# A change to a kernel

A Trainium2 kernel in raw Bass. Each change is traced through the code before it is run; then its result is given, and at the end why.

## The inputs

The reference program's inputs, by name, type and shape:

~~~text
x: float32 [1250, 768]
src: int32 [41250]
dst: int32 [41250]
L0_gnn_W1: float32 [768, 768]
L0_gnn_att_src1: float32 [768]
L0_gnn_att_dst1: float32 [768]
L0_gnn_b1: float32 [768]
L0_gnn_W2: float32 [768, 768]
L0_gnn_att_src2: float32 [768]
L0_gnn_att_dst2: float32 [768]
L0_gnn_b2: float32 [768]
L0_mix_Wq: float32 [768, 768]
L0_mix_bq: float32 [768]
L0_mix_Wk: float32 [768, 768]
L0_mix_bk: float32 [768]
L0_mix_Wv: float32 [768, 768]
L0_mix_bv: float32 [768]
L0_mix_Wo: float32 [768, 768]
L0_mix_bo: float32 [768]
L0_mix_projection_matrix: float32 [12, 64, 64]
L0_ffn_Wg: float32 [768, 4]
L0_ffn_bg: float32 [4]
L0_ffn_W1: float32 [4, 768, 384]
L0_ffn_b1: float32 [4, 384]
L0_ffn_W2: float32 [4, 384, 768]
L0_ffn_b2: float32 [4, 768]
~~~

## The kernel

This version passes the check below. Parts that the changes do not touch are left out, as marked.

~~~python
import numpy as np
import concourse.bass as bass
from concourse import mybir
from contextlib import ExitStack
F32 = mybir.dt.float32
BF16 = mybir.dt.bfloat16
F16 = mybir.dt.float16
I32 = mybir.dt.int32
U16 = mybir.dt.uint16
ALU = mybir.AluOpType
ACT = mybir.ActivationFunctionType
AX_X = mybir.AxisListType.X
ds = bass.ds
P = 128
N = 1250
D = 768
E = 41250
R = 125
T = N // R
K = D // P
HALF = D // 2
# ... lines 22 to 32 left out
G = N // GD
# ... lines 34 to 42 left out
NB = G // BG
BS = BG * WC
# ... lines 45 to 51 stand in the diff
    with ctx:
        def sb(name, shape, dt=F32):
            return ctx.enter_context(nc.sbuf_tensor(name, shape, dt))[:]
        stage_sems = []
        def sem(name):
            stage_sems.append(nc.alloc_semaphore(name))
            return stage_sems[-1]
        def clear_sems():
            nc.clear_and_free_semaphores(stage_sems)
            nc.all_engine_barrier()
            stage_sems.clear()
# ... lines 63 to 65 left out
        xn_d = dram("xn_d", [N, D])
        xT_d = dram("xT_d", [T, P, K * R])
        mT_d = dram("mT_d", [T, P, K * R])
        x2_d = dram("x2_d", [N, D])
        xa_d = dram("xa_d", [N, D])
        x1_d = dram("x1_d", [N, D])
        xl_d = dram("xl_d", [N, D])
# ... lines 73 to 76 left out
        ones = sb("ones", [P, P])
        tri = sb("tri", [R, R])
        def cut(at, *shape, dt=F32):
            n = int(np.prod(shape))
            words = n if dt in (F32, I32) else (n + 1) // 2
            a = mem[:, at:at + words]
            if dt != F32:
                a = a.bitcast(dt)[:, 0:n]
            if len(shape) == 2:
                a = a.rearrange("p (a b) -> p a b", b=shape[1])
            if len(shape) == 3:
                a = a.rearrange("p (a b c) -> p a b c", b=shape[1], c=shape[2])
            return a
        ps = ctx.enter_context(nc.psum_tensor("ps", [P, 8, 512], F32))[:]
        AT_X, AT_C, AT_W1, AT_V, AT_WQ, AT_WK, AT_S = 0, 7680, 13930, 18538, 26278, 30886, 35506
        x_all = cut(AT_X, T, D)
# ... lines 93 to 111 left out
        vcol = sb("vcol", [P, K, 2])
        key_n = sb("key_n", [P, 1])
        unseen = sb("unseen", [P, 1], I32)
        es, ed, es_n, ed_n = (sb(n, [P, T]) for n in ("es", "ed", "es_next", "ed_next"))
# ... lines 116 to 123 left out
        def project(lhs, w, bank, rows=slice(0, R), more=0):
            for a in range(2):
                for k in range(K):
                    last = nc.tensor.matmul(ps[:R, bank + a, 0:HALF + a * more], lhs[:, k, rows], w[:, k, a * HALF:(a + 1) * HALF + a * more],
                                            start=(k == 0), stop=(k == K - 1))
            return last
# ... lines 130 to 133 left out
        def halves(ap):
            return ap.rearrange("p (a n) -> p a n", a=2)
# ... lines 136 to 175 left out
        gate = sem("gate")
        with nc.Block() as block:
            @block.sync
            def _(sp):
# ... lines 180 to 199 left out
            def _(pool):
# ... lines 201 to 238 left out
            def _(act):
# ... lines 240 to 291 left out
            def _(dve):
# ... lines 293 to 393 left out
            def _(pe):
# ... lines 395 to 441 left out
                for m in range(2):
# ... lines 443 to 449 left out
                    if m == 0:
                        pe.wait_ge(w_keys, 4)
                        for n, keys in enumerate((w_lo, w_key)):
# ... lines 453 to 455 left out
                                    last = nc.tensor.transpose(ps[:, 4 + n, at:at + GH], keys[h][:R, c * P:(c + 1) * P], ident[:R, :R])
                        last.then_inc(k_T, 1)
# ... lines 458 to 465 stand in the diff
        hot_key = [cut(AT_S + 2 * D + 2 * K * R + 3750 + 500 * i, KEYS, BS, dt=F16) for i in range(3)]
        top = [sb(f"top{u}", [P, NH]) for u in range(2)]
# ... lines 468 to 472 left out
        with nc.Block() as block:
            @block.sync
            def _(sp):
                with sp.Fori(0, T // 2) as i:
                    for u in range(2):
                        sp.wait_ge(k_mm, i * 2 + (u + 1))
                        sp.dma_start(xTb[u], xT_d[ds(i * 2 + u, 1), :, :]).then_inc(xTld[u], 16)
                with sp.Fori(0, T) as i:
                    sp.dma_start(x_all[:R, ds(i, 1), :].rearrange("p o n -> p (o n)"), xn_d[ds(i * R, R), :]).then_inc(x_back, 16)
                sp.wait_ge(x_back, 16 * T)
            @block.scalar
            def _(act):
                act.sem_inc(adj_ev, 2)
                with act.Fori(0, T // 2) as i:
                    def count_batches(batches):
                        for b in batches:
                            act.wait_ge(adj, i * 5 + (b + 3))
                            o = counts[:R, :, ds(i * (5 * BG * GD) + b * BG * GD, BG * GD)].rearrange("p t j -> p j t")
                            nc.scalar.activation(o, ps[:R, 6 + b % 2, 0:BG * KEYS].rearrange("p (j t) -> p j t", t=T),
                                                 ACT.Copy).then_inc(adj_ev, 1)
                    def exp_k(u):
                        act.wait_ge(k_s, i * 2 + (u + 1))
                        nc.scalar.activation(kt[u][:R], kt[u][:R], ACT.Exp).then_inc(k_e, 1)
                    count_batches(range(0, 2))
                    exp_k(0)
                    count_batches(range(2, 4))
                    exp_k(1)
                    count_batches(range(4, 5))
            @block.vector
            def _(dve):
                dve.sem_inc(k_b, 2)
                dve.sem_inc(esd, 4)
                with dve.Fori(0, T // 2) as i:
                    def shift_k(u):
# ... lines 507 to 509 left out
                        nc.vector.tensor_tensor(halves(kt[u][:R]), ps[:R, 2 * u:2 * u + 2, 0:HALF], halves(bk_row[:R]), ALU.add).then_inc(k_b, 1)
# ... lines 511 to 531 left out
            def _(pe):
# ... lines 533 to 538 left out
                with pe.Fori(0, T // 2) as i:
                    def project_k(u):
# ... lines 541 to 543 left out
                        project(xTb[u], WkP, 2 * u, more=2).then_inc(k_mm, 1)
# ... lines 545 to 553 left out
                    def add_kv(u):
                        pe.wait_ge(k_e, i * 2 + (u + 1))
                        for k in range(K):
                            last = nc.tensor.matmul(ps[:, 4 + k // 3, k % 3 * KV:k % 3 * KV + KV], kt[u][:R, k * P:(k + 1) * P],
                                                    v_all[:R, ds(i * 2 + u, 1), k * KV:(k + 1) * KV].rearrange("p o n -> p (o n)"),
# ... lines 559 to 562 left out
                    project_k(1)
                    count_batches(range(2, 3))
# ... lines 565 to 572 stand in the diff
        none_of = cut(AT_S + 4 * EP + N // 2, R, dt=F16)
        src_hot = [cut(AT_S + 4 * EP + N // 2 + R * (1 + u), R, dt=F16) for u in range(2)]
        dst_hot = [cut(AT_S + 4 * EP + N // 2 * (2 + u) + R * 3, N, dt=F16) for u in range(2)]
# ... lines 576 to 578 left out
        with nc.Block() as block:
            @block.sync
            def _(sp):
                left = sp.value_load(unseen[0:1, 0:1], min_val=0, max_val=E)
                with sp.If(left != 0):
                    sp.dma_start(esrc_i[:R], src.rearrange("(p n) -> p n", p=R)).then_inc(e_ld, 16)
                    sp.dma_start(edst_i[:R], dst.rearrange("(p n) -> p n", p=R)).then_inc(e_ld, 16)
                sp.nop()
            @block.gpsimd
            def _(pool):
                left = pool.value_load(unseen[0:1, 0:1], min_val=0, max_val=E)
                with pool.If(left != 0):
                    nc.gpsimd.iota(node_no, [[1, N]], base=0, channel_multiplier=0, allow_small_or_imprecise_dtypes=True).then_inc(e_no, 1)
                    nc.gpsimd.memset(none_of, 0.0).then_inc(e_no, 1)
                pool.nop()
            @block.scalar
            def _(act):
                left = act.value_load(unseen[0:1, 0:1], min_val=0, max_val=E)
                with act.If(left != 0):
                    with act.Fori(0, T) as t:
                        act.wait_ge(e_all, t + 1)
                        for src_ap, cols in ((ps[:R, 0:2, 0:500], slice(0, 1000)), (ps[:R, 2:3, 0:250], slice(1000, N))):
                            to = counts[:R, ds(t, 1), cols].rearrange("p o n -> p (o n)")
                            nc.scalar.activation(to.rearrange("p (a n) -> p a n", a=src_ap.shape[1]), src_ap, ACT.Copy).then_inc(e_out, 1)
                act.nop()
            @block.vector
            def _(dve):
# ... lines 606 to 628 left out
            def _(pe):
# ... lines 630 to 655 left out
        W2_s = W1_s
# ... lines 657 to 662 left out
        B = T // 2
# ... lines 664 to 666 left out
        def in_banks(bank, rows=R):
# ... lines 668 to 670 left out
        class Gat:
            def __init__(self, l, es, ed):
# ... lines 673 to 689 left out
                self.y_rd = sem(f"y_ready_l{l}")
                self.o_mm = sem(f"product_in_psum_l{l}")
                self.o_rd = sem(f"product_read_l{l}")
            def rows_pe(self, pe, n, bank):
                pe.wait_ge(self.diag_ready, n + 1)
                for s, (a, b) in enumerate(SPLIT):
                    last = nc.tensor.matmul(ps[:R, bank + s, 0:b - a], ones[:R, :R], diag[n % 2][:R, a:b], start=True, stop=True)
                last.then_inc(self.row_in_psum, 1)
            def rows_act(self, act, banks):
                for n, (row, bank) in enumerate(zip((row_s, row_1), banks)):
# ... lines 700 to 712 stand in the diff
                    nc.vector.scalar_tensor_tensor(like(row_2[:R, cols], cols), like(row_1[:R, cols], cols), NEG_SLOPE, src_ap,
                                                   ALU.mult, ALU.subtract).then_inc(self.rows_ready, 1)
                for src_ap, cols in in_banks(bank):
                    nc.vector.tensor_tensor(like(row_1[:R, cols], cols), like(row_1[:R, cols], cols), src_ap, ALU.subtract).then_inc(self.rows_ready, 1)
                dve.wait_ge(self.rows_ready, 4)
            def score_act(self, act, b):
                for j in range(T):
# ... lines 720 to 722 left out
                    nc.scalar.activation(e2_buf[j % 4][:R], row_2[:R, ds(b * (2 * R), 2 * R)], ACT.Identity,
# ... lines 724 to 726 left out
            def score_dve(self, dve, b):
                dve.wait_ge(self.att_ready, b + 1)
                for j in range(T):
# ... lines 730 to 732 left out
                    nc.vector.scalar_tensor_tensor(e_buf[:R, j, :], row_1[:R, ds(b * (2 * R), 2 * R)], self.es[:R, j:j + 1], e2_buf[j % 4][:R],
                                                   ALU.add, ALU.max).then_inc(self.score_ready, 1)
            def att_dve(self, dve, b):
                dve.wait_ge(self.score_exp, b + 1)
                dve.wait_ge(self.y_mm, b * 3 + 3)
                nc.vector.scalar_tensor_tensor(att[:R], e_buf[:R], 1.0, counts[:R, :, ds(b * (2 * R), 2 * R)], ALU.min, ALU.mult).then_inc(self.att_ready, 1)
# ... lines 739 to 776 left out
            def act_all(self, act, tail):
                act.sem_inc(self.y_rd, 3)
                def body(b, more):
                    if more:
                        self.score_act(act, b + 1)
                    for n in range(3):
# ... lines 783 to 785 left out
                        nc.scalar.activation(yb[:, 2 * n:2 * n + 2, :].rearrange("p k n -> p (k n)"), ps[:, n, 0:4 * R], ACT.Copy).then_inc(self.y_rd, 1)
# ... lines 787 to 792 left out
            def pe_all(self, pe, w):
                pe.sem_inc(self.o_mm, 2)
                with pe.Fori(0, B) as b:
                    pe.wait_ge(self.att_ready, b + 2)
                    for n in range(3):
                        pe.wait_ge(self.y_rd, b * 3 + (n + 1))
# ... lines 799 to 805 left out
                    for u in range(2):
                        last = nc.tensor.matmul(ps[:R, 3, u:u + 1], z_part[:R, u * R:(u + 1) * R], ones[:R, 0:1], start=True, stop=True)
                    last.then_inc(self.z_mm, 1)
                    for u in range(2):
                        pe.wait_ge(self.o_rd, b * 2 + (u + 1))
                        for a in range(2):
                            for k in range(K):
                                if u == 0 and a == 0 and k % 2 == 0:
                                    pe.wait_ge(self.y_rd, b * 3 + (4 + k // 2))
                                last = nc.tensor.matmul(ps[:R, 4 + 2 * u + a, 0:HALF], yb[:, k, u * R:(u + 1) * R], w[:, k, a * HALF:(a + 1) * HALF],
                                                        start=(k == 0), stop=(k == K - 1))
                        last.then_inc(self.o_mm, 1)
        clear_sems()
        gate = sem("gate_queries")
        Wo_s = cut(AT_V, K, D)
        xTc = [cut(AT_V + K * D + K * R * u, K, R) for u in range(2)]
        qt = [cut(AT_V + K * D + 2 * K * R + D * u, D) for u in range(2)]
        vrow = cut(37136, 2, D)
# ... lines 824 to 826 left out
        kvT = cut(37136 + 5 * D, K, P)
        mTs = [cut(37136 + 6 * D + K * R * u, K, R) for u in range(2)]
        ksum_row = cut(43244, D)
# ... lines 830 to 836 stand in the diff
        kcol = sb("kcol", [P, K])
        g1 = Gat(1, es, ed)
        wold, bld3 = sem("wo_loaded"), sem("row_biases_loaded")
        kv_z, kv_rd, kv_T, kv_Tc, cnt_l = sem("kvb_zeroed"), sem("kvb_ready"), sem("kv_transposed"), sem("kvT_ready"), sem("loops_counted")
        cd, c_mm, c_row = sem("column_on_diagonal"), sem("column_row_in_psum"), sem("column_row_ready")
        xTcld = [sem(f"xTc_loaded{u}") for u in range(2)]
        mT_st = [sem(f"mT_stored{u}") for u in range(2)]
        q_mm, q_b, q_x, q_s, q_e, q_n = sem("q_in_psum"), sem("q_biased"), sem("q_max"), sem("q_shifted"), sem("q_exp"), sem("q_norm_step")
        q_rd, q_T, q_Tc = sem("q_ready"), sem("q_transposed"), sem("mT_ready")
        pn_cp = sem("penalty_kept")
        prs, pn_mm, pn_ev = sem("presence_ready"), sem("penalty_in_psum"), sem("penalty_stored")
        M_mm, M_rd = sem("m_in_psum"), sem("m_ready")
        PIECES = [(0, 4), (4, 8), (8, 10)]
        with nc.Block() as block:
            @block.sync
            def _(sp):
                for u in range(2):
                    sp.dma_start(xTc[u], xT_d[u]).then_inc(xTcld[u], 16)
                sp.dma_start(Wo_s, Wo.rearrange("(k p) n -> p k n", p=P)).then_inc(wold, 16)
                with sp.Fori(1, T // 2) as i:
                    for u in range(2):
                        sp.wait_ge(q_mm, i * 2 + (u + 1))
                        sp.dma_start(xTc[u], xT_d[ds(i * 2 + u, 1), :, :]).then_inc(xTcld[u], 16)
            @block.gpsimd
            def _(pool):
                nc.gpsimd.memset(kvb, 0.0).then_inc(kv_z, 1)
                pool.sem_inc(pn_cp, 2)
                with pool.Fori(0, T // 2) as i:
                    for u in range(2):
                        pool.wait_ge(pn_ev, i * 6 + (3 * u + 5))
                        nc.gpsimd.tensor_copy(penalty[:R, ds(i * 2 + u, 1), :].rearrange("p o n -> p (o n)"), pen_u[u][:R]).then_inc(pn_cp, 1)
            @block.scalar
            def _(act):
                act.dma_start(b1_row, b1.partition_broadcast(P)).then_inc(bld3, 16)
                act.dma_start(bb_row, b2.partition_broadcast(P)).then_inc(bld3, 16)
# ... lines 872 to 879 stand in the diff
                    act.sem_inc(mT_st[u], 16)
                def penalties(i, u):
                    for n, (a, b) in enumerate(PIECES):
                        act.wait_ge(pn_mm, i * 6 + (3 * u + n + 7))
                        if n == 0:
                            act.wait_ge(g1.best_found, i * 2 + (u + 1))
                            act.wait_ge(pn_cp, i * 2 + (u + 1))
                        nc.scalar.activation(pen_u[u][:R, a * R:b * R], ps[:R, 6 + (3 * u + n) % 2, 0:(b - a) * R], ACT.Identity, scale=HIDE, bias=hide[:R]).then_inc(pn_ev, 1)
                def store_mT(n, u):
                    act.wait_ge(q_T, n * 2 + (u + 3))
                    act.wait_ge(mT_st[u], n * 16 + 16)
                    nc.scalar.activation(mTs[u].rearrange("p (a k) n -> p a k n", a=2), chunk3(ps[:, 4:6], R), ACT.Copy).then_inc(q_Tc, 1)
                    act.wait_ge(q_Tc, n * 2 + (u + 2))
                    act.dma_start(mT_d[ds(n * 2 + u, 1), :, :], mTs[u]).then_inc(mT_st[u], 16)
# ... lines 894 to 902 left out
                    nc.scalar.activation(qt[1][:R], qt[1][:R], ACT.Exp).then_inc(q_e, 1)
                with act.Fori(0, 1) as i:
# ... lines 905 to 920 stand in the diff
            @block.vector
            def _(dve):
                spread_diagonal(es, diag[0]).then_inc(g1.diag_ready, 1)
# ... lines 924 to 932 left out
                spread_diagonal(ed, diag[1]).then_inc(g1.diag_ready, 1)
                def column_on_diagonal(col):
# ... lines 935 to 940 stand in the diff
                dve.wait_ge(cnt_l, T)
                dve.sem_inc(q_b, 2)
# ... lines 943 to 948 stand in the diff
                    for u in range(2):
                        t1 = i * 2 + (u + 1)
                        dve.wait_ge(pn_mm, i * 6 + (3 * u + 3))
                        nc.vector.tensor_scalar(pres[u][:R], counts[:R, :, ds(i * (2 * R) + u * R, R)], 1.0, None, ALU.min).then_inc(prs, 1)
                        dve.wait_ge(q_mm, t1 + 2)
                        dve.wait_ge(q_T, t1)
                        nc.vector.tensor_tensor(halves(qt[u][:R]), ps[:R, 2 * u:2 * u + 2, 0:HALF], halves(bq_row[:R]), ALU.add).then_inc(q_b, 1)
# ... lines 956 to 960 left out
                        dve.wait_ge(pn_ev, i * 6 + (3 * u + 5))
                        dve.sem_inc(gate, 1)
                        nc.vector.tensor_tensor_reduce(out=row_2[:R], in0=pen_u[u][:R], in1=row_s[:R],
                                                       scale=1.0, scalar=-3e38, op0=ALU.add, op1=ALU.max, accum_out=best_u[u][:R]).then_inc(g1.best_found, 1)
                        dve.wait_ge(q_e, t1)
                        nc.vector.tensor_tensor(tmp[:R], qt[u][:R], ksum_row[:R], ALU.mult).then_inc(q_n, 1)
                        dve.wait_ge(q_n, i * 8 + (4 * u + 1))
                        nc.vector.tensor_reduce(nrm[u][:R], tmp[:R].rearrange("p (h m) -> p h m", m=HD), AX_X, ALU.add).then_inc(q_n, 1)
                        dve.wait_ge(g1.best_found, t1 + 2)
                        nc.vector.tensor_copy(best[:R, ds(i * 2 + u, 1)], best_u[u][:R]).then_inc(g1.m_step, 1)
                        dve.wait_ge(q_n, i * 8 + (4 * u + 2))
                        nc.vector.tensor_scalar(rn[u][:R], nrm[u][:R], MIX_EPS, None, ALU.add).then_inc(q_n, 1)
                        dve.wait_ge(q_n, i * 8 + (4 * u + 3))
                        nc.vector.reciprocal(rr[u][:R], rn[u][:R]).then_inc(q_n, 1)
# ... lines 975 to 986 stand in the diff
            @block.tensor
            def _(pe):
                g1.rows_pe(pe, 0, 0)
                pe.wait_ge(kv_rd, 6)
                g1.rows_pe(pe, 1, 5)
                for k in range(K):
                    last = nc.tensor.transpose(ps[:, 3 + k // 3, k % 3 * P:k % 3 * P + P], kvb[:, k, :], ident)
                last.then_inc(kv_T, 1)
# ... lines 995 to 1006 stand in the diff
                def project_q(i, u):
                    pe.wait_ge(xTcld[u], i * 16 + 16)
                    pe.wait_ge(q_b, i * 2 + (u + 1))
                    project(xTc[u], WqP, 2 * u).then_inc(q_mm, 1)
                def transpose_presence(i, u):
                    pe.wait_ge(prs, i * 2 + (u + 1))
                    for n, (a, b) in enumerate(PIECES):
                        pe.wait_ge(pn_ev, i * 6 + (3 * u + n + 1))
# ... lines 1015 to 1018 left out
                def transpose_q(n, u):
                    pe.wait_ge(q_rd, n * 2 + (u + 1))
                    pe.wait_ge(q_Tc, n * 2 + (u + 1))
                    transposes(qt[u], 4).then_inc(q_T, 1)
# ... lines 1023 to 1031 left out
                    body(i, True)
                with pe.Fori(1, T // 2) as i:
# ... lines 1034 to 1064 stand in the diff
                    act.sem_inc(x2_st[u], 16)
                def relu(b, u):
                    act.wait_ge(g1.o_rd, b * 2 + (u + 3))
                    nc.scalar.activation(x2s[u][:R], x2s[u][:R], ACT.Relu).then_inc(o_r, 1)
                    act.wait_ge(o_r, b * 2 + (u + 1))
                    act.dma_start(x2_d[ds(b * (2 * R) + u * R, R), :], x2s[u][:R]).then_inc(x2_st[u], 16)
                g1.act_all(act, relu)
                for u in range(2):
                    act.wait_ge(x2_st[u], 16 * (B + 1))
            @block.vector
            def _(dve):
                dve.sem_inc(esd4, 1)
                def finish(b, u):
                    dve.wait_ge(x2_st[u], b * 16 + 16)
                    nc.vector.scalar_tensor_tensor(halves(x2s[u][:R]), ps[:R, 4 + 2 * u:6 + 2 * u, 0:HALF], rz[:R, u:u + 1], halves(b1_row[:R]),
                                                   ALU.mult, ALU.add).then_inc(g1.o_rd, 1)
                    dve.wait_ge(o_r, b * 2 + (u + 1))
                    for n in range(2):
                        dve.wait_ge(esd4, b * 4 + (2 * u + n + 1))
                        nc.vector.tensor_tensor_reduce(out=junk4[:R], in0=x2s[u][:R], in1=vrow[:R, n, :], scale=1.0, scalar=0.0,
                                                       op0=ALU.mult, op1=ALU.add, accum_out=esed[:R, n:n + 1]).then_inc(esd4, 1)
                    dve.wait_ge(esd4, b * 4 + (2 * u + 3))
                    for to, n in ((es_n, 0), (ed_n, 1)):
                        nc.vector.tensor_copy(to[:R, ds(b * 2 + u, 1)], esed[:R, n:n + 1]).then_inc(es4, 1)
                    dve.wait_ge(es4, b * 4 + (2 * u + 2))
                g1.dve_all(dve, finish)
# ... lines 1091 to 1142 stand in the diff
                nc.vector.tensor_tensor(bb_row[:R], bb_row[:R], bo_row[:R], ALU.add).then_inc(bsum, 1)
                dve.wait_ge(bsum, 1)
                def add(lo, hi):
# ... lines 1146 to 1153 stand in the diff
                dve.wait_ge(g2.row_copied, 2)
                dve.wait_ge(g2.row_in_psum, 2)
                for t in range(T):
# ... lines 1157 to 1177 stand in the diff
                mix(1, FIRST)
# ... lines 1179 to 1186 stand in the diff
        x6 = [cut(AT_S + D * (4 + u), D) for u in range(2)]
        xl = [cut(AT_S + D * (6 + u), D) for u in range(2)]
        junk6 = cut(AT_S + D * 8, D)
        fb1_row = cut(AT_S + D * 9, NEXP * FH)
# ... lines 1191 to 1197 stand in the diff
        xl_st = [sem(f"xl_stored{u}") for u in range(2)]
        l_st, l_mv, l_ve, l_rs, xl_rd, lg_s, lg_c = (sem("ln6_stats"), sem("ln6_mean_var"), sem("ln6_var_eps"), sem("ln6_rstd"),
                                                     sem("xl_ready"), sem("logit_step"), sem("logits_copied"))
        with nc.Block() as block:
            @block.sync
            def _(sp):
                sp.dma_start(wg_row, wgT_d.rearrange("(o e) d -> o e d", o=1).to_broadcast([P, NEXP, D])).then_inc(wgld, 16)
                sp.dma_start(bg_row, bg.partition_broadcast(P)).then_inc(wgld, 16)
                for u in range(2):
                    sp.wait_ge(xa_st[u], 16 * (T // 2 + 1))
                with sp.Fori(0, B) as i:
                    for u in range(2):
                        sp.wait_ge(x1_st[u], i * 16 + 16)
                        sp.sem_inc(sp_gate, 1)
                        sp.wait_ge(xl_rd, i * 2 + (u + 1))
                        sp.sem_inc(sp_gate, 1)
                        sp.dma_start(x6[u][:R], xa_d[ds(i * (2 * R) + u * R, R), :]).then_inc(xald[u], 16)
            @block.gpsimd
            def _(pool):
                with pool.Fori(0, B) as i:
                    for u in range(2):
                        t1 = i * 2 + (u + 1)
                        pool.wait_ge(l_mv, t1)
                        nc.gpsimd.tensor_tensor(veps[u][:R], mv[u][:R, 1:2], eps[:R], ALU.add).then_inc(l_ve, 1)
                        pool.wait_ge(l_ve, t1)
                        nc.gpsimd.tensor_tensor(rstd[u][:R], veps[u][:R], mhalf[:R], ALU.pow).then_inc(l_rs, 1)
            @block.scalar
            def _(act):
# ... lines 1226 to 1231 left out
                def store(b, u):
                    act.wait_ge(g2.o_rd, b * 2 + (u + 3))
                    act.dma_start(x1_d[ds(b * (2 * R) + u * R, R), :], x6[u][:R]).then_inc(x1_st[u], 16)
                    act.wait_ge(xl_rd, b * 2 + (u + 3))
                    act.dma_start(xl_d[ds(b * (2 * R) + u * R, R), :], xl[u][:R]).then_inc(xl_st[u], 16)
                g2.act_all(act, store)
                for u in range(2):
                    act.wait_ge(x1_st[u], 16 * (B + 1))
                    act.wait_ge(xl_st[u], 16 * (B + 1))
                act.wait_ge(f1ld, 16 * (NEXP + 1))
            @block.vector
            def _(dve):
# ... lines 1244 to 1246 left out
                def finish(b, u):
                    t1 = b * 2 + (u + 1)
                    dve.wait_ge(xald[u], b * 16 + 16)
                    nc.vector.scalar_tensor_tensor(halves(x6[u][:R]), ps[:R, 4 + 2 * u:6 + 2 * u, 0:HALF], rz[:R, u:u + 1], halves(x6[u][:R]),
                                                   ALU.mult, ALU.add).then_inc(g2.o_rd, 1)
                    dve.wait_ge(g2.o_rd, t1 + 2)
                    for a in range(2):
                        nc.vector.bn_stats(stats[u][:R, a, :], x6[u][:R, a * HALF:(a + 1) * HALF]).then_inc(l_st, 1)
                    dve.wait_ge(l_st, b * 4 + (2 * u + 2))
                    dve.sem_inc(gate, 1)
# ... lines 1257 to 1270 left out
                    nc.vector.tensor_tensor(logits[:R, ds(b * 2 + u, 1), :].rearrange("p o e -> p (o e)"), lg[:R], bg_row[:R], ALU.add).then_inc(lg_c, 1)
                g2.dve_all(dve, finish)
            @block.tensor
            def _(pe):
# ... lines 1275 to 1282 stand in the diff
            return cut(at[0] - int(np.prod(shape)), *shape, dt=dt)
        lmax, slot_f, slot_t, tile_f, within = (small(T) for _ in range(5))
        eq, oh, pos = (small(T, NEXP) for _ in range(3))
# ... lines 1286 to 1313 left out
        with nc.Block() as block:
            @block.sync
            def _(sp):
                for e in range(NEXP):
                    sp.dma_start(F2_l[:, :, e * D:(e + 1) * D], F2[e].rearrange("(k p) f -> p k f", p=P)).then_inc(f2ld, 16)
                sp.dma_start(fb2_row, fb2.rearrange("(o e) d -> o (e d)", o=1).to_broadcast([P, NEXP * D])).then_inc(f2ld, 16)
            @block.gpsimd
            def _(pool):
                for to, pattern, base, by_row in ((tile_no, [[1, EXPERT_TILES]], 0, 0), (lane, [[1, P]], 0, 0), (node_f, [[R, T]], 1, 1),
                                                  (past_node, [[P, EXPERT_TILES]], N + 1, 1)):
                    nc.gpsimd.iota(to, pattern, base=base, channel_multiplier=by_row, allow_small_or_imprecise_dtypes=True).then_inc(rt_c, 1)
# ... lines 1325 to 1351 left out
            def _(act):
# ... lines 1353 to 1383 left out
            def _(dve):
# ... lines 1385 to 1448 left out
            def _(pe):
# ... lines 1450 to 1474 left out
                def body(i, us, more):
# ... lines 1476 to 1491 left out
                    for u in us:
                        pe.wait_ge(h_c, i * 2 + (u + 1))
                        if u in more:
                            pe.wait_ge(t_c, i * 2 + (u + 3))
                        pe.wait_ge(f2ld, 16 * (NEXP + 1))
                        for a in range(2):
                            for k in range(KF):
                                last = nc.tensor.matmul(ps[:, 2 * u + a, 0:HALF], hT[u][:, k, :], F2_l[:, k, ds(who[u] * D + a * HALF, HALF)],
# ... lines 1500 to 1512 left out
_INS = ["x", "src", "dst", "L0_gnn_W1", "L0_gnn_att_src1", "L0_gnn_att_dst1", "L0_gnn_b1", "L0_gnn_W2", "L0_gnn_att_src2",
# ... lines 1514 to 1523 stand in the diff
    nc = bacc.Bacc("TRN2", target_bir_lowering=False, num_devices=1)
    arrays = {n: np.ascontiguousarray(inputs[n]) for n in _INS}
    program(nc, arrays)
    r = run_bass_kernel_spmd(nc, [arrays], core_ids=[0])
    return r.results[0]["out"]
~~~

## The check

Each version is built for the chip and then run in the instruction-level simulator with its race detector on. The run must end, and the outputs must be finite and agree with the reference within bounds. A version can fail by a data race, a semaphore race, a deadlock, NaN or inf, wrong values, a read of memory that it has not written, or a refusal by the build. The simulator fills memory that was never written with NaN and refuses most reads of bytes that still belong to an earlier tile.

## Change 1, to the kernel above

~~~diff
--- before.py
+++ after.py
@@ -45,7 +45,7 @@
 KEYS = GD * T
 SPLIT = [(0, 500), (500, 1000), (1000, 1250)]
 EXPERT_TILES = (N + NEXP * (P - 1)) // P
-def gps_layer(nc, ins, out, stages=99):
+def gps_layer(nc, ins, out):
     (x, src, dst, W1, as1, ad1, b1, W2, as2, ad2, b2, Wq, bq, Wk, bk, Wv, bv, Wo, bo, proj,
      Wg, bg, F1, fb1, F2, fb2) = ins
     ctx = ExitStack()
@@ -458,8 +458,6 @@
                 pe.wait_ge(f_FE, 2 * K + 2)
                 pe.wait_ge(u_st, 3)
                 nc.tensor.matmul(ps[:, 3, 2:3], ones, key_n, start=True, stop=True).then_inc(u_mm1, 1)
-        if stages == 1:
-            return
         xTb = [cut(AT_S + 2 * D + K * R * u, K, R) for u in range(2)]
         kt = [cut(AT_S + D * u, D) for u in range(2)]
         hot_lo = [cut(AT_S + 2 * D + 2 * K * R + 1250 * i, R, BS, dt=F16) for i in range(3)]
@@ -565,8 +563,6 @@
                     add_kv(0)
                     count_batches(range(3, 5))
                     add_kv(1)
-        if stages == 2:
-            return
         esrc_i, edst_i = (cut(AT_S + EP * n, EP, dt=I32) for n in range(2))
         esrc_f, edst_f = (cut(AT_S + EP * (2 + n), EP) for n in range(2))
         node_no = cut(AT_S + 4 * EP, N, dt=F16)
@@ -700,13 +696,14 @@
                     act.wait_ge(self.row_in_psum, n + 1)
                     for src_ap, cols in in_banks(bank):
                         nc.scalar.activation(like(row[:R, cols], cols), src_ap, ACT.Copy).then_inc(self.row_copied, 1)
-            def shift_dve(self, dve, bank, m0):
+            def shift_dve(self, dve, m0):
                 nc.vector.tensor_scalar(es02[:R], self.es[:R], NEG_SLOPE, None, ALU.mult).then_inc(self.m_step, 1)
                 nc.vector.tensor_tensor(m_sum[:R], best[:R], self.ed[:R], ALU.add).then_inc(self.m_step, 1)
                 dve.wait_ge(self.m_step, m0 + 2)
                 nc.vector.scalar_tensor_tensor(m_col[:R], m_sum[:R], NEG_SLOPE, m_sum[:R], ALU.mult, ALU.max).then_inc(self.m_step, 1)
                 dve.wait_ge(self.m_step, m0 + 3)
                 spread_diagonal(m_col, diag[0]).then_inc(self.diag_ready, 1)
+            def shift_rows_dve(self, dve, bank):
                 dve.wait_ge(self.row_in_psum, 3)
                 dve.wait_ge(self.row_copied, 4)
                 for src_ap, cols in in_banks(bank):
@@ -830,7 +827,7 @@
         tmp = cut(44012, D)
         M_s = WqP
         pres = [cut(46210 + N * 3 + N // 2 * u, T, R, dt=BF16) for u in range(2)]
-        pen_u = [cut(37136 + N // 2 * u, N, dt=BF16) for u in range(2)]
+        pen_u = [cut((44780, 37136 + 4 * D)[u], N, dt=BF16) for u in range(2)]
         nrm = [sb(f"nrm{u}", [P, NH]) for u in range(2)]
         rn = [sb(f"rn{u}", [P, NH]) for u in range(2)]
         rr = [sb(f"rr{u}", [P, NH]) for u in range(2)]
@@ -872,8 +869,9 @@
                 g1.rows_act(act, (0, 5))
                 act.wait_ge(kv_T, 1)
                 nc.scalar.activation(kvT.rearrange("p (a k) n -> p a k n", a=2), chunk3(ps[:, 3:5], P), ACT.Copy).then_inc(kv_Tc, 1)
-                act.wait_ge(c_mm, 1)
-                nc.scalar.activation(halves(ksum_row), ps[:, 0:2, 0:HALF], ACT.Copy).then_inc(c_row, 1)
+                for n, to in enumerate((ksum_row, vrow[:, 0, :], vrow[:, 1, :])):
+                    act.wait_ge(c_mm, n + 1)
+                    nc.scalar.activation(halves(to), ps[:, 2 * (n % 2):2 * (n % 2) + 2, 0:HALF], ACT.Copy).then_inc(c_row, 1)
                 act.sem_inc(q_Tc, 1)
                 act.sem_inc(pn_ev, 2)
                 for u in range(2):
@@ -905,16 +903,16 @@
                     body(i, True)
                 with act.Fori(1, T // 2) as i:
                     body(i, False)
+                def copy_M(ks):
+                    for k in ks:
+                        act.wait_ge(M_mm, k + 1)
+                        nc.scalar.activation(halves(M_s[:, k, :]), ps[:, 2 * (k % 2):2 * (k % 2) + 2, 0:HALF], ACT.Copy).then_inc(M_rd, 1)
+                copy_M(range(0, 3))
                 with act.Fori(T // 2 - 1, T // 2) as n:
                     store_mT(n, 1)
-                for k in range(K):
-                    act.wait_ge(M_mm, k + 1)
-                    nc.scalar.activation(halves(M_s[:, k, :]), ps[:, 2 * (k % 2):2 * (k % 2) + 2, 0:HALF], ACT.Copy).then_inc(M_rd, 1)
+                copy_M(range(3, K))
                 act.wait_ge(pn_cp, T + 2)
                 g1.first_act(act)
-                for v in range(2):
-                    act.wait_ge(c_mm, v + 2)
-                    nc.scalar.activation(halves(vrow[:, v, :]), ps[:, 0:2, 0:HALF], ACT.Copy).then_inc(c_row, 1)
                 for u in range(2):
                     act.wait_ge(mT_st[u], 16 * (T // 2 + 1))
                 act.wait_ge(bld3, 32)
@@ -935,6 +933,9 @@
                     return nc.vector.tensor_tensor(tmp.rearrange("p (k n) -> p k n", n=P), ident.unsqueeze(1).to_broadcast([P, K, P]),
                                                    col.unsqueeze(2).to_broadcast([P, K, P]), ALU.mult)
                 column_on_diagonal(kcol).then_inc(cd, 1)
+                for v in range(2):
+                    dve.wait_ge(c_mm, v + 1)
+                    column_on_diagonal(vcol[:, :, v]).then_inc(cd, 1)
                 for t in range(T):
                     own = counts[:R, t, t * R:(t + 1) * R]
                     nc.vector.tensor_tensor(own, own, ident[:R, :R], ALU.add).then_inc(cnt_l, 1)
@@ -943,6 +944,7 @@
                 dve.sem_inc(q_T, 2)
                 dve.sem_inc(g1.best_found, 2)
                 dve.wait_ge(c_row, 1)
+                dve.wait_ge(c_mm, 3)
                 dve.wait_ge(g1.row_in_psum, 2)
                 dve.wait_ge(g1.row_copied, 2)
                 with dve.Fori(0, T // 2) as i:
@@ -975,12 +977,8 @@
                         dve.wait_ge(q_n, i * 8 + (4 * u + 4))
                         nc.vector.tensor_tensor(heads, heads, rr[u][:R].unsqueeze(2).to_broadcast([R, NH, HD]), ALU.mult).then_inc(q_rd, 1)
                 dve.wait_ge(g1.m_step, T)
-                g1.shift_dve(dve, 5, T)
-                dve.wait_ge(q_n, 4 * T)
-                for v in range(2):
-                    if v:
-                        dve.wait_ge(c_mm, v + 1)
-                    column_on_diagonal(vcol[:, :, v]).then_inc(cd, 1)
+                g1.shift_dve(dve, T)
+                g1.shift_rows_dve(dve, 5)
                 dve.wait_ge(q_T, T + 2)
                 dve.wait_ge(M_mm, K)
                 g1.first_dve(dve)
@@ -995,12 +993,15 @@
                 def column_row(n):
                     pe.wait_ge(cd, n + 1)
                     for a in range(2):
-                        last = nc.tensor.matmul(ps[:, a, 0:HALF], ones, tmp[:, a * HALF:(a + 1) * HALF], start=True, stop=True)
+                        last = nc.tensor.matmul(ps[:, 2 * (n % 2) + a, 0:HALF], ones, tmp[:, a * HALF:(a + 1) * HALF], start=True, stop=True)
                     last.then_inc(c_mm, 1)
                 pe.wait_ge(g1.row_copied, 2)
                 column_row(0)
+                pe.wait_ge(kv_Tc, 1)
+                column_row(1)
                 pe.wait_ge(c_row, 1)
-                pe.wait_ge(kv_Tc, 1)
+                column_row(2)
+                pe.wait_ge(c_row, 3)
                 pe.wait_ge(g1.row_copied, 4)
                 pe.sem_inc(q_mm, 2)
                 pe.sem_inc(pn_mm, 6)
@@ -1034,31 +1035,47 @@
                     body(i, False)
                 pe.wait_ge(q_b, T + 2)
                 pe.wait_ge(wold, 16)
-                for k in range(K):
-                    if k == 2:
-                        with pe.Fori(T // 2 - 1, T // 2) as n:
-                            transpose_q(n, 1)
-                    if k >= 2:
-                        pe.wait_ge(M_rd, k - 1)
-                    for a in range(2):
-                        last = nc.tensor.matmul(ps[:, 2 * (k % 2) + a, 0:HALF], kvT[:, k, :], Wo_s[:, k, a * HALF:(a + 1) * HALF], start=True, stop=True)
-                    last.then_inc(M_mm, 1)
+                def mixer_weights(ks):
+                    for k in ks:
+                        if k >= 2:
+                            pe.wait_ge(M_rd, k - 1)
+                        for a in range(2):
+                            last = nc.tensor.matmul(ps[:, 2 * (k % 2) + a, 0:HALF], kvT[:, k, :], Wo_s[:, k, a * HALF:(a + 1) * HALF], start=True, stop=True)
+                        last.then_inc(M_mm, 1)
+                mixer_weights(range(0, 3))
+                with pe.Fori(T // 2 - 1, T // 2) as n:
+                    transpose_q(n, 1)
+                pe.wait_ge(pn_ev, 3 * T + 2)
                 pe.wait_ge(q_Tc, T + 1)
-                pe.wait_ge(pn_ev, 3 * T + 2)
                 g1.rows_pe(pe, 2, 5)
-                pe.wait_ge(M_rd, K)
-                for v in range(2):
-                    if v:
-                        pe.wait_ge(c_row, v + 1)
-                    column_row(v + 1)
-        if stages == 3:
-            return
+                mixer_weights(range(3, K))
+        mTe = [cut(42512 + K * R * u, K, R) for u in range(2)]
+        xa = [cut(40208 + D * u, D) for u in range(2)]
+        xe = [cut(37136 + D * (1 + u), D) for u in range(2)]
+        bo_row = cut(37136, D)
+        g2 = Gat(2, es_n, ed_n)
+        sp_gate = sem("sp_gate")
+        bold, bsum = sem("bo_loaded"), sem("biases_added")
+        x2_back, w2ld, wgt = sem("x2_back"), sem("w2_loaded"), sem("wg_transposed")
+        mld = [sem(f"mT_loaded{u}") for u in range(2)]
+        x5ld = [sem(f"x5_loaded{u}") for u in range(2)]
+        xa_st = [sem(f"xa_stored{u}") for u in range(2)]
+        m_mm, m_a, m_b = sem("mix_in_psum"), sem("mix_added"), sem("bias_added")
+        FIRST = 3
+        def mix_tile(pe, i, u):
+            pe.wait_ge(mld[u], i * 16 + 16)
+            pe.wait_ge(m_a, i * 2 + (u + 1))
+            project(mTe[u], M_s, (0, 3)[u]).then_inc(m_mm, 1)
         x2s = [cut(40208 + D * u, D) for u in range(2)]
         junk4 = cut(41744, D)
         esed = sb("esed", [P, 2])
         x2_st = [sem(f"x2_stored{u}") for u in range(2)]
         o_r, esd4, es4 = sem("x2_relu"), sem("es4_step"), sem("es4_copied")
         with nc.Block() as block:
+            @block.sync
+            def _(sp):
+                for u in range(2):
+                    sp.dma_start(mTe[u], mT_d[u]).then_inc(mld[u], 16)
             @block.scalar
             def _(act):
                 for u in range(2):
@@ -1091,52 +1108,48 @@
             @block.tensor
             def _(pe):
                 g1.pe_all(pe, W1_s)
-        if stages == 4:
-            return
-        clear_sems()
-        mTe = [cut(42512 + K * R * u, K, R) for u in range(2)]
-        xa = [cut(40208 + D * u, D) for u in range(2)]
-        bo_row = cut(37136, D)
-        g2 = Gat(2, es_n, ed_n)
-        bold, bsum = sem("bo_loaded"), sem("biases_added")
-        x2_back, w2ld, wgt = sem("x2_back"), sem("w2_loaded"), sem("wg_transposed")
-        mld = [sem(f"mT_loaded{u}") for u in range(2)]
-        x5ld = [sem(f"x5_loaded{u}") for u in range(2)]
-        xa_st = [sem(f"xa_stored{u}") for u in range(2)]
-        m_mm, m_a, m_b = sem("mix_in_psum"), sem("mix_added"), sem("bias_added")
-        FIRST = 3
+                pe.sem_inc(m_a, 2)
+                with pe.Fori(0, 1) as i:
+                    pe.wait_ge(g1.y_rd, 3 * B + 3)
+                    mix_tile(pe, i, 0)
         with nc.Block() as block:
             @block.sync
             def _(sp):
                 sp.dma_start(bo_row, bo.partition_broadcast(P)).then_inc(bold, 16)
-                with sp.Fori(0, T // 2) as i:
-                    for u in range(2):
-                        sp.wait_ge(m_mm, i * 2 + (u + 1))
-                        sp.dma_start(mTe[u], mT_d[ds(i * 2 + u, 1), :, :]).then_inc(mld[u], 16)
-                        sp.wait_ge(xa_st[u], i * 16 + 16)
-                        sp.dma_start(xa[u][:R], x[ds(i * (2 * R) + u * R, R), :]).then_inc(x5ld[u], 16)
+                def load(i, more):
+                    for u in range(2):
+                        sp.wait_ge(m_a, i * 2 + (u + 1))
+                        sp.sem_inc(sp_gate, 1)
+                        sp.dma_start(xe[u][:R], x[ds(i * (2 * R) + u * R, R), :]).then_inc(x5ld[u], 16)
+                    if more:
+                        for u in range(2):
+                            sp.wait_ge(m_mm, i * 2 + (u + 1))
+                            sp.dma_start(mTe[u], mT_d[ds(i * 2 + (2 + u), 1), :, :]).then_inc(mld[u], 16)
+                with sp.Fori(0, T // 2 - 1) as i:
+                    load(i, True)
+                with sp.Fori(T // 2 - 1, T // 2) as i:
+                    load(i, False)
                 sp.dma_start(wgT_d.rearrange("e (d o) -> e d o", o=1), Wg.rearrange("d (e o) -> e d o", o=1),
                              allow_slow_non_contiguous=True).then_inc(wgt, 16)
                 sp.wait_ge(wgt, 16)
             @block.scalar
             def _(act):
-                act.dma_start(W2_s, W2.rearrange("(k p) n -> p k n", p=P)).then_inc(w2ld, 16)
                 for u in range(2):
                     act.sem_inc(xa_st[u], 16)
                 g2.rows_act(act, (5, 5))
-                with act.Fori(0, T) as t:
-                    act.dma_start(x_all[:R, ds(t, 1), :].rearrange("p o n -> p (o n)"), x2_d[ds(t * R, R), :]).then_inc(x2_back, 16)
+                act.dma_start(W2_s, W2.rearrange("(k p) n -> p k n", p=P)).then_inc(w2ld, 16)
                 def store(lo, hi):
                     with act.Fori(lo, hi) as i:
                         for u in range(2):
                             act.wait_ge(m_b, i * 2 + (u + 1))
                             act.dma_start(xa_d[ds(i * (2 * R) + u * R, R), :], xa[u][:R]).then_inc(xa_st[u], 16)
+                            act.dma_start(x_all[:R, ds(i * 2 + u, 1), :].rearrange("p o n -> p (o n)"),
+                                          x2_d[ds(i * (2 * R) + u * R, R), :]).then_inc(x2_back, 16)
                 store(0, FIRST)
                 g2.first_act(act)
                 store(FIRST, T // 2)
             @block.vector
             def _(dve):
-                dve.sem_inc(m_a, 2)
                 spread_diagonal(g2.es, diag[0]).then_inc(g2.diag_ready, 1)
                 spread_diagonal(g2.ed, diag[1]).then_inc(g2.diag_ready, 1)
                 dve.wait_ge(bold, 16)
@@ -1146,8 +1159,9 @@
                     with dve.Fori(lo, hi) as i:
                         for u in range(2):
                             dve.wait_ge(x5ld[u], i * 16 + 16)
-                            dve.wait_ge(m_mm, i * 2 + (u + 3))
-                            nc.vector.tensor_tensor(halves(xa[u][:R]), halves(xa[u][:R]), ps[:R, (0, 3)[u]:(0, 3)[u] + 2, 0:HALF], ALU.add).then_inc(m_a, 1)
+                            dve.wait_ge(m_mm, i * 2 + (u + 1))
+                            dve.wait_ge(xa_st[u], i * 16 + 16)
+                            nc.vector.tensor_tensor(halves(xa[u][:R]), halves(xe[u][:R]), ps[:R, (0, 3)[u]:(0, 3)[u] + 2, 0:HALF], ALU.add).then_inc(m_a, 1)
                             dve.wait_ge(m_a, i * 2 + (u + 3))
                             nc.vector.tensor_tensor(xa[u][:R], xa[u][:R], bb_row[:R], ALU.add).then_inc(m_b, 1)
                 add(0, 1)
@@ -1157,21 +1171,20 @@
                     nc.vector.tensor_tensor_reduce(out=row_2[:R], in0=penalty[:R, t, :], in1=row_s[:R], scale=1.0, scalar=-3e38,
                                                    op0=ALU.add, op1=ALU.max, accum_out=best[:R, t:t + 1]).then_inc(g2.best_found, 1)
                     dve.wait_ge(g2.best_found, t + 1)
-                add(1, FIRST)
-                g2.shift_dve(dve, 5, 0)
-                add(FIRST, FIRST + 1)
+                add(1, 2)
+                g2.shift_dve(dve, 0)
+                add(2, FIRST)
+                g2.shift_rows_dve(dve, 5)
                 g2.first_dve(dve)
-                add(FIRST + 1, T // 2)
+                add(FIRST, T // 2)
             @block.tensor
             def _(pe):
-                pe.sem_inc(m_mm, 2)
                 def mix(lo, hi):
                     with pe.Fori(lo, hi) as i:
                         for u in range(2):
-                            pe.wait_ge(mld[u], i * 16 + 16)
-                            pe.wait_ge(m_a, i * 2 + (u + 1))
-                            project(mTe[u], M_s, (0, 3)[u]).then_inc(m_mm, 1)
-                mix(0, 1)
+                            mix_tile(pe, i, u)
+                with pe.Fori(0, 1) as i:
+                    mix_tile(pe, i, 1)
                 g2.rows_pe(pe, 0, 5)
                 pe.wait_ge(g2.row_copied, 2)
                 g2.rows_pe(pe, 1, 5)
@@ -1179,8 +1192,6 @@
                 pe.wait_ge(g2.row_copied, 4)
                 g2.rows_pe(pe, 2, 5)
                 mix(FIRST, T // 2)
-        if stages == 5:
-            return
         F1_l = cut(AT_WQ, K, NEXP * FH)
         F2_l = cut(0, KF, NEXP * D)
         wg_row = cut(AT_S, NEXP, D)
@@ -1191,7 +1202,7 @@
         bg_row = sb("bg_row", [P, NEXP])
         lg = sb("lg", [P, NEXP])
         logits = sb("logits", [P, T, NEXP])
-        gate, sp_gate = sem("gate_second"), sem("sp_gate")
+        gate = sem("gate_second")
         f1ld, wgld = sem("ffn_w1_loaded"), sem("gate_rows_loaded")
         xald = [sem(f"xa_loaded{u}") for u in range(2)]
         x1_st = [sem(f"x1_stored{u}") for u in range(2)]
@@ -1275,8 +1286,6 @@
                 pe.wait_ge(x2_back, 16 * T)
                 pe.wait_ge(w2ld, 16)
                 g2.pe_all(pe, W2_s)
-        if stages == 6:
-            return
         at = [9216 + 2 * D]
         def small(*shape, dt=F32):
             at[0] += int(np.prod(shape))
@@ -1514,10 +1523,10 @@
         "L0_gnn_att_dst2", "L0_gnn_b2", "L0_mix_Wq", "L0_mix_bq", "L0_mix_Wk", "L0_mix_bk", "L0_mix_Wv", "L0_mix_bv",
         "L0_mix_Wo", "L0_mix_bo", "L0_mix_projection_matrix", "L0_ffn_Wg", "L0_ffn_bg", "L0_ffn_W1", "L0_ffn_b1",
         "L0_ffn_W2", "L0_ffn_b2"]
-def program(nc, arrays, stages=99):
+def program(nc, arrays):
     ins = [nc.dram_tensor(n, arrays[n].shape, mybir.dt.from_np(arrays[n].dtype), kind="ExternalInput").ap() for n in _INS]
     out = nc.dram_tensor("out", [N, D], F32, kind="ExternalOutput").ap()
-    gps_layer(nc, ins, out, stages)
+    gps_layer(nc, ins, out)
 def kernel(**inputs):
     import concourse.bacc as bacc
     from concourse.bass_utils import run_bass_kernel_spmd
~~~

### Trace

**Step 1, the hunks in order.**
- The `stages` argument and its early returns go, in `gps_layer` and `program`.
- `shift_dve` splits. The column part ends at `diag_ready`; `shift_rows_dve` takes the waits on `row_in_psum` 3 and `row_copied` 4 and the row arithmetic.
- `pen_u` moves from words 37136 and 37761 to 44780 and 40208, 625 words each.
- ACT copies three column rows early (`ksum_row`, both `vrow` rows), from banks 0-1, 2-3, 0-1. The late `vrow` copies go. `copy_M` splits around `store_mT`.
- DVE puts both `vcol` columns on `tmp` early and waits `c_mm` 3.
- PE runs `column_row` 0, 1, 2 early. The `M` products split 0-2 and 3-5, with `rows_pe(2, 5)` between; the last `M_rd` wait goes.
- `mTe`, `xa`, `xe`, `g2` and the mixer semaphores are created before stage 4. `clear_sems()` there goes.
- Stage 4 loads both `mTe` slots and ends with mixer tile 0.
- Stage 5 loads x into `xe`, adds into `xa`, interleaves the `x_all` reloads with stores, and reorders adds and shifts.
- `sp_gate` is created earlier.

**Step 2, column rows in PSUM.** Could the three products collide with the row broadcasts or the kv transpose? `rows_pe(pe, 0, 0)` fills banks 0-2, `rows_pe(pe, 1, 5)` banks 5-7, and the transposes banks 3-4. `column_row(0)` writes 0-1 after `row_copied` 2, which is row 0 copied in its two parts. `column_row(1)` writes 2-3 after `kv_Tc` 1, when ACT has read 3-4. `column_row(2)` writes 0-1 after `c_row` 1. PE then waits `c_row` 3 before `project_q` reuses 0-3. Each bank has a completion wait, which answers the collision rule in the Trainium skill's PSUM page.

**Step 3, the single `tmp`.** DVE writes kcol and gives `cd` 1. It waits `c_mm` 1 before vcol 0 and `c_mm` 2 before vcol 1, so PE has finished reading each time. The query loop writes `tmp` only after `dve.wait_ge(c_mm, 3)`. Is there a cycle? `c_mm` 2 needs `kv_Tc`, which ACT gives after `kv_T`, which PE issues before any column row. `c_mm` 3 needs `c_row` 1 and `cd` 3. None of these needs a later DVE instruction. `vcol` is not written by the printed stage 3 lines; its writer is left out.

**Step 4, the bytes of `pen_u` and `vrow`.** `vrow` takes 37136 to 38672, exactly where `pen_u` used to lie, and now lives through the query loop. `pen_u[1]` takes 40208 to 40833, ending before `kvT` at 40976. If `kvb` lies there, its last read is the transpose behind `kv_T`, and ACT waits `kv_T` before any penalty write. `pen_u[0]` takes 44780 to 45405; `tmp` ends at 44780 and `pres` starts above 46210. Who else owns 44780 to 45405 stands in left-out lines. The retained `act.wait_ge(pn_cp, T + 2)` holds `first_act` until the pool has read `pen_u`.

**Step 5, the M products.** With T = 10, PE waits `q_b` 12, so banks 0-3 are read. Products 0 and 1 use 0-1 and 2-3; product 2 waits `M_rd` 1. ACT runs `copy_M(range(0, 3))` with `M_mm` 1 to 3, all issued before PE's `transpose_q`. ACT's `store_mT` then waits `q_T` 12, which that transpose gives. PE waits `pn_ev` 32 and `q_Tc` 11, freeing banks 4-7, and `rows_pe(2, 5)` waits `diag_ready` 3. DVE gives that after its loop, which depends on no `M_mm`. Product 3 waits `M_rd` 2, product 5 waits 4. ACT waits `M_mm` 4 to 6. DVE's `first_dve` still comes after `M_mm` 6. No cycle appears.

Does the lost `M_rd` 6 wait matter? `M_s` and banks 0-3 are next touched by PE in the next block. ACT finishes its copies before its part of this block ends, so the join between blocks, on which stage 3 to stage 4 already rested, orders them.

**Step 6, mixer tile 0 in stage 4.** `mTe` occupies 42512 to 44012; `junk4` ends at 42512 and `x2s` at 41744. Its source `mT_d` is complete, since ACT waits `mT_st` 96 in stage 3. Stage 4's other buffers are placed in left-out lines. PE waits `mld[0]` 16, `m_a` 1 (raised to 2 by PE itself) and `y_rd` 18. `act_all` begins with 3 and adds three per b, so 3 + 15 = 18 means the last copy from banks 0-2 is done. The tile writes banks 0-1; `z` is in bank 3 and `finish` reads 4-7. `b*3 + 6` at b = 4 is also 18, so the value is reachable.

**Step 7, mixer counts in stage 5.** `m_mm` now starts at 0. Tile (0,0) gives 1 in stage 4 and tile (0,1) gives 2, matching `i * 2 + (u + 1)`. Tile (1,0) needs `m_a` 3, which the add of (0,0) gives. Tile (4,1) needs 10, which is 2 + 8 adds. SP refills `mTe[u]` after the tile that read it: i = 0 loads tiles 2 and 3, i = 3 loads 8 and 9. `mld` reaches 80, as the last wait asks. Each slot has its own semaphore with one load in flight, as the Trainium skill's DMA page requires.

**Step 8, `xe` and `xa`.** `xe` takes 37904 to 39440, over `vrow`'s second row and probably `b1_row`, both last read in stage 4. `bo_row` stops at 37904. SP overwrites `xe[u]` only after the add counted in `m_a`. `xa[u]` is overwritten after `xa_st` reaches i*16+16: 16 preset, 32 after the first store, 80 for i = 4. The bias add waits `m_a` i*2+u+3, its own producer.

**Step 9, order across stage 5 engines.** PE: tile (0,1), rows 0 and 1, mix 1-2, row 2, mix 3-4. Mix i = 2 needs `m_a` 6, given by `add(1, 2)`, which precedes `shift_dve`. Row 2 needs `diag_ready` 3 from that shift. `add(2, FIRST)` needs `m_mm` 6, available before row 2. `shift_rows_dve` then finds row 2. ACT's stores through i = 2 need `m_b` 6, given before `shift_rows_dve`; `first_act` follows. `add(4)` needs store 3, after `first_act`, which runs beside `first_dve`. It advances.

**Step 10, reloads and semaphores.** `x_all` is last read in stage 4, and `x2_st` is waited there. Ten reloads give `x2_back` 160, the value PE waits in stage 6. `W2_s` overwrites W1 only in stage 5, and `w2ld` is waited. Without the clear, `g1` and `g2` semaphores coexist under distinct suffixes. The core has 256, of which some are reserved; printed names look under that, though the total cannot be formed. `sp_gate` and `gate` are only incremented in the printed lines.

**Step 11, weighing.** No printed line yields a fault. The riskiest new access is the stage 4 product into banks 0-1, closed by `pe.wait_ge(g1.y_rd, 3 * B + 3)`. What remains open is unseen placement at 44780 and of stage 4 buffers against `mTe`. The forecast is a pass, with a data race as the residual risk.

Verdict before the run: it passes the check (chance of passing: 80 in 100).

### Result

The version passed the check.

## Why change 1 passed

A near version failed with a data race:

~~~text
PsumBankConflict: PSUM bank conflict (core 0): PE WRITE(ps) and the earlier Activation READ(ps) both use PSUM bank 5, partitions 0-31, and nothing orders them: the earlier instruction is Activation instruction #175 and engine PE is only synchronized with Activation instructions through #172.
Prior Instruction I-2011 : ACT Activation wait:S[mT_stored1]>=80 out=[dt.float32@mem_set+42494:[[51300, 128], [1, 750]]] in=[dt.float32@ps_set+2048:[[4096, 128], [512, 2], [1, 375]], 0, 1, 0] func=ActivationFunctionType.Copy  update:S[mT_ready]++1
[cut]
~~~

From that version to this one (the hunks that bear on the fault; 7 others are left out):

~~~diff
--- before.py
+++ after.py
@@ -1051,9 +1047,7 @@
                     transpose_q(n, 1)
                 pe.wait_ge(pn_ev, 3 * T + 2)
-                pe.wait_ge(q_Tc, T)
+                pe.wait_ge(q_Tc, T + 1)
                 g1.rows_pe(pe, 2, 5)
                 mixer_weights(range(3, K))
-        if stages == 3:
-            return
         mTe = [cut(42512 + K * R * u, K, R) for u in range(2)]
         xa = [cut(40208 + D * u, D) for u in range(2)]
~~~

The tightest place is the reuse of bank 5 after the query loop. `g1.rows_pe(pe, 2, 5)` writes banks 5, 6 and 7, while ACT's last `store_mT(n, 1)` copies `ps[:, 4:6]`, banks 4 and 5.

The count closes it. `act.sem_inc(q_Tc, 1)` gives 1 and ten `store_mT` copies give 10, so `pe.wait_ge(q_Tc, T + 1)` asks for 11: every copy done. `pe.wait_ge(pn_ev, 3 * T + 2)`, 32 = 2 + 30, covers the penalty reads of banks 6 and 7.

The near version waits for `T`, that is 10, one copy short. Its message fits: the ACT read has two banks of 375 columns from offset 2048, bank 4. It writes at 42494 = 41744 + 750, which is `mTs[1]`, and waits `S[mT_stored1]>=80`, so n = 4. That is the last copy, ACT #175, while PE is synchronized only through #172. The PE side is likely the first broadcast of `rows_pe(pe, 2, 5)`; the printed message does not name it.

The deciding count comes from the code. The rule that two engines must not touch one bank and quadrant unordered is in the message and in the Trainium skill's PSUM page. A collision on the chip is not run.

The trace in hindsight. The forecast was right. Step 5 decided it: it recounts `q_Tc` 11 and `pn_ev` 32 as freeing banks 4-7, and the `q_Tc` wait is the one that the near version has one too low.

"Exactly" in step 4 is loose: the old `pen_u` slots ended at 38386, short of the end of `vrow` at 38672.

Steps 4 and 8 guessed at the places of `kvb` and `b1_row`. Step 5 took the join between blocks as given, and steps 4, 6 and 9 rested partly on left-out placements, `first_act` and `first_dve`. The pass settles, for the simulator and the build only, the doubts over 44780, `mTe` beside the other stage 4 buffers, and the semaphore total.

To carry over. When another engine's write to reused PSUM banks waits on a counter, add the preset to every increment and check that the wait includes the last reader of those banks; here 1 + 10 required `T + 1`.
